# A change to a kernel

A Trainium2 kernel in Tile. Each change is traced through the code before it is run; then its result is given, and at the end why.

## The inputs

From the reference program:

~~~python
kernel_name = 'mk_adj_ffn_d2_adj_256_067d38'
~~~

The reference program's inputs, by name, type and shape:

~~~text
x: float32 [64, 256, 256]
adj: int32 [256, 256]
L0_gnn_W: float32 [256, 256]
L0_gnn_a: float32 [128]
L0_ffn_weight: float32 [256, 256]
L0_ffn_bias: float32 [256]
L1_gnn_W: float32 [256, 256]
L1_gnn_a: float32 [512, 1]
L1_ffn_router_w: float32 [8, 256]
L1_ffn_w1: float32 [8, 256, 256]
L1_ffn_b1: float32 [8, 256]
L1_ffn_w2: float32 [8, 256, 256]
L1_ffn_b2: float32 [8, 256]
~~~

## The kernel

This version passes the check below. Lines that stand in the diff are not repeated here, as marked.

~~~python
from contextlib import ExitStack, nullcontext
import concourse.bass as bass
import concourse.tile as tile
from concourse import mybir
from concourse._compat import with_exitstack
from concourse.masks import make_identity
F32 = mybir.dt.float32
I32 = mybir.dt.int32
AF = mybir.ActivationFunctionType
ALU = mybir.AluOpType
AX = mybir.AxisListType
P = 128
def rows_to_all(ap: bass.AP, n: int) -> bass.AP:
    return bass.AP(tensor=ap.tensor, offset=ap.offset, ap=[[0, P], [1, n]])
@with_exitstack
def kernel_body(
    ctx: ExitStack,
    tc: tile.TileContext,
    x: bass.AP,
    adj: bass.AP,
    w0: bass.AP,
    a0: bass.AP,
    wf: bass.AP,
    bf: bass.AP,
    w1g: bass.AP,
    a1g: bass.AP,
    router: bass.AP,
    w1: bass.AP,
    b1: bass.AP,
    w2: bass.AP,
    b2: bass.AP,
    out: bass.AP,
):
    nc = tc.nc
    B, N, D = x.shape
    E = router.shape[0]
    H = 4
# ... lines 38 to 77 stand in the diff
            for j in range(NT):
                nc.tensor.transpose(
                    pm[:, j, t * P : (t + 1) * P], mf[:, t, j * P : (j + 1) * P], ident
                )
# ... lines 82 to 87 stand in the diff
        for k in range(KT):
            nc.sync.dma_start(
# ... lines 90 to 98 stand in the diff
                    prod, wx[:, k, :, :d], av[:, s : s + 1, :].to_broadcast([P, heads, d])
                )
                nc.vector.tensor_reduce(wx[:, k, :, c : c + 1], prod, AX.X, ALU.add)
            nc.vector.tensor_scalar(
                wx[:, k, :, d + 1 : d + 2], wx[:, k, :, d + 1 : d + 2], 1.0 - slope, None,
                op0=ALU.mult,
            )
            nc.vector.tensor_scalar(
# ... lines 107 to 116 stand in the diff
    for t in range(KT):
        for k in range(KT):
            nc.tensor.transpose(
# ... lines 120 to 127 stand in the diff
    pr = psum.tile([P, KT, E], F32, tag="tr", name="pr")
    for k in range(KT):
        nc.tensor.transpose(pr[:, k, :], r_in[:, k * P : (k + 1) * P], ident[:E, :E])
# ... lines 131 to 139 stand in the diff
        )
        nc.scalar.dma_start(
            out=wt[:, C_W2:C_B1].rearrange("p (k f) -> p k f", k=KT),
            in_=w2[e].rearrange("(k p) f -> p k f", p=P),
        )
        nc.scalar.dma_start(out=wt[:, C_B1:C_B2], in_=b1[e].rearrange("(t p) -> p t", p=P))
        nc.scalar.dma_start(out=wt[:, C_B2:], in_=rows_to_all(b2[e], D))
        nc.scalar.dma_start(out=wpack[e], in_=wt)
    zero = const.tile([P, 2, D], F32, tag="zero", name="zero")
    nc.gpsimd.memset(zero, 0.0)
    xs_d, ys_d = [], []
    for i in range(2):
        xs = tc.dram_tile([SLOTS * P, D], F32, name=f"xs_{i}")
# ... lines 153 to 174 stand in the diff
    k128 = const.tile([P, NTG], F32, tag="k128", name="k128")
    nc.gpsimd.iota(
        k128, pattern=[[P, NTG]], base=0, channel_multiplier=0,
        allow_small_or_imprecise_dtypes=True,
    )
    jrow = const.tile([1, SLOTS], F32, tag="jrow", name="jrow")
    nc.gpsimd.iota(
# ... lines 182 to 252 stand in the diff
                        pv[:, h, :], z[:, j, t * P : (t + 1) * P], q[:, j, h, : d + 1],
# ... lines 254 to 330 stand in the diff
            [P] + shape, dt, tag=name, name=f"{name}_{g}", bufs=bufs
        )
        emb = em8[:, None, :].to_broadcast([P, nt, E])
        ohs, tops, lcur = [], [], lg
        for k in range(2):
            top = rt([nt], f"top{k}")
            nc.vector.tensor_reduce(top, lcur, AX.X, ALU.max)
            eq = rt([nt, E], "eq")
            nc.vector.tensor_tensor(
                eq, lcur, top[:, :, None].to_broadcast([P, nt, E]), ALU.is_equal
            )
            nc.vector.tensor_tensor(eq, eq, emb, ALU.mult)
            first = rt([nt], "first")
            nc.vector.tensor_reduce(first, eq, AX.X, ALU.min)
            oh = rt([nt, E], f"oh{k}")
            nc.vector.tensor_tensor(
                oh, emb, first[:, :, None].to_broadcast([P, nt, E]), ALU.is_equal
            )
            ohs.append(oh)
            tops.append(top)
            if k == 0:
# ... lines 352 to 357 stand in the diff
        wt0, wt1 = rt([nt], "wt0", 2), rt([nt], "wt1", 2)
# ... lines 359 to 373 stand in the diff
                run[:, e, :], ones[:, :nt], tot[:, e, :], 0.0, ALU.mult, ALU.add
            )
        over = rt([E, nt], "over")
        nc.vector.tensor_tensor(
            over, run[:, :, nt - 1 : nt].to_broadcast([P, E, nt]),
            k128[:, None, :nt].to_broadcast([P, E, nt]), ALU.is_gt,
        )
        tiles = rt([E], "tiles")
        nc.vector.tensor_reduce(tiles, over, AX.X, ALU.add)
        ends = rt([E], "ends")
        nc.vector.tensor_tensor_scan(ends, ones[:, :E], tiles, 0.0, ALU.mult, ALU.add)
        start = rt([E], "start")
        nc.vector.tensor_sub(start, ends, tiles)
        nc.vector.tensor_scalar(start, start, float(P), None, op0=ALU.mult)
# ... lines 388 to 393 stand in the diff
            pf32 = rt([nt], "pf32")
            nc.vector.tensor_reduce(pf32, ohs[k], AX.X, ALU.add)
# ... lines 396 to 407 stand in the diff
        nc.vector.tensor_copy(ei, ef)
        return pos, (wt0, wt1), ei
    def send(g, t, xn, pos):
        for k in range(2):
            d = nc.gpsimd.indirect_dma_start(
                out=xs_d[g % 2][:, :],
                out_offset=bass.IndirectOffsetOnAxis(ap=pos[k][:, t : t + 1], axis=0),
                in_=xn, in_offset=None,
            )
            tc.declare_no_dep(
                d.ins, group=f"send{g}", reason="the rows of a group are all different"
            )
            tc.add_to_no_dep_group(f"send{g}", d.ins)
    fetched = []
# ... lines 422 to 508 stand in the diff
]
_OUTS = [((64, 256, 256), "float32")]
def kernel(**inputs):
    import numpy as _np
    import concourse.bacc as _bacc
    import concourse.tile as _tile
    from concourse import mybir as _mybir
    from concourse.bass_utils import run_bass_kernel_spmd as _run
    nc = _bacc.Bacc("TRN2", target_bir_lowering=False, num_devices=1)
    arrays, args = {}, []
    for name in _INS:
        a = _np.ascontiguousarray(inputs[name])
        arrays[f"in_{name}_dram"] = a
        args.append(
            nc.dram_tensor(
                f"in_{name}_dram", a.shape, _mybir.dt.from_np(a.dtype), kind="ExternalInput"
            ).ap()
        )
    for i, (shape, dtype) in enumerate(_OUTS):
        dt = _mybir.dt.from_np(_np.dtype(dtype))
        args.append(nc.dram_tensor(f"out_{i}_dram", shape, dt, kind="ExternalOutput").ap())
    with _tile.TileContext(nc) as tc:
        kernel_body(tc, *args)
    r = _run(nc, [arrays], core_ids=[0])
    got = tuple(r.results[0][f"out_{i}_dram"] for i in range(len(_OUTS)))
    return got[0]
~~~

## The check

Each version is built for the chip and then run in the instruction-level simulator with its race detector on. The run must end, and the outputs must be finite and agree with the reference within bounds. A version can fail by a data race, a semaphore race, a deadlock, NaN or inf, wrong values, a read of memory that it has not written, or a refusal by the build. The simulator fills memory that was never written with NaN and refuses most reads of bytes that still belong to an earlier tile. Tile gives a tile its slot at its first write; tiles of one tag take their slots in the order in which the code first writes them, while other ready work may be reordered; a deadlock over slots is found when the kernel is built.

## Change 1, to the kernel above

~~~diff
--- before.py
+++ after.py
@@ -38,40 +38,42 @@
     HD = D // H
     KT = D // P
     NT = N // P
-    NPAIR = B // 2
-    TT = 2 * NT
-    TOK = 2 * N
     EPS = 1e-5
-    GROUPS = (9, 9, 8, 6)
-    assert sum(GROUPS) == NPAIR
-    NTG = max(GROUPS) * TT
+    SLOPE0, SLOPE1 = 0.2, 0.01
+    GROUPS = (8, 16, 16, 16, 8)
+    assert sum(GROUPS) == B
+    NTG = max(GROUPS) * NT
     SLOTS = 2 * NTG + E - 1
-    SLOPE0, SLOPE1 = 0.2, 0.01
+    TICKS = 3
     const = ctx.enter_context(tc.tile_pool(name="const", bufs=1))
     io = ctx.enter_context(tc.tile_pool(name="io", bufs=2))
     work = ctx.enter_context(tc.tile_pool(name="work", bufs=2))
-    head = ctx.enter_context(tc.tile_pool(name="head", bufs=4))
     small = ctx.enter_context(tc.tile_pool(name="small", bufs=4))
-    keep = ctx.enter_context(tc.tile_pool(name="keep", bufs=2))
+    keep = ctx.enter_context(tc.tile_pool(name="keep", bufs=1))
     psum = ctx.enter_context(tc.tile_pool(name="psum", bufs=2, space=bass.MemoryType.PSUM))
     x_rows = x.rearrange("b n d -> (b n) d")
     out_rows = out.rearrange("b n d -> (b n) d")
-    def load_pair(p):
-        t = io.tile([P, TT, D], F32, tag="xin", name=f"xin_{p}")
+    def load_batch(b):
+        t = io.tile([P, NT, D], F32, tag="xin", name=f"xin_{b}", bufs=6)
         nc.sync.dma_start(
-            out=t, in_=x_rows[p * TOK : (p + 1) * TOK, :].rearrange("(t p) d -> p t d", p=P)
+            out=t, in_=x_rows[b * N : (b + 1) * N, :].rearrange("(t p) d -> p t d", p=P)
         )
         return t
-    xin = {0: load_pair(0)}
+    AHEAD = 3
+    xin = {b: load_batch(b) for b in range(AHEAD)}
     ident = const.tile([P, P], F32, tag="ident", name="ident")
     make_identity(nc, ident)
+    ones = const.tile([P, P], F32, tag="ones", name="ones")
+    nc.vector.memset(ones, 1.0)
+    mean_w = const.tile([P, P], F32, tag="mean_w", name="mean_w")
+    nc.vector.memset(mean_w, 1.0 / D)
     mhalf = const.tile([P, NT], F32, tag="mhalf", name="mhalf")
     nc.vector.memset(mhalf, -0.5)
     adj_i = const.tile([P, NT, N], adj.dtype, tag="adj_i", name="adj_i")
     nc.sync.dma_start(out=adj_i, in_=adj.rearrange("(t p) j -> p t j", p=P))
     masks = []
     for layer, op in enumerate((ALU.is_gt, ALU.not_equal)):
-        mf = work.tile([P, NT, N], F32, tag="xnT", name=f"maskf{layer}")
+        mf = work.tile([P, NT, N], F32, tag="xT", name=f"maskf{layer}", bufs=4)
         nc.vector.tensor_scalar(mf, adj_i, 0.0, None, op0=op)
         pm = psum.tile([P, NT, N], F32, tag="tr", name="pm")
         for t in range(NT):
@@ -82,6 +84,12 @@
         m = const.tile([P, NT, N], F32, tag=f"mask{layer}", name=f"mask{layer}")
         nc.vector.tensor_copy(m, pm)
         masks.append(m)
+    def center(w, cols):
+        pc = psum.tile([P, cols], F32, tag="mm", name="pc", bufs=3)
+        for k in range(KT):
+            nc.tensor.matmul(pc, mean_w, w[:, k, :], start=(k == 0), stop=(k == KT - 1))
+        for k in range(KT):
+            nc.vector.tensor_sub(w[:, k, :], w[:, k, :], pc)
     def gnn_weights(w, a, heads, slope, name):
         d = D // heads
         wx = const.tile([P, KT, heads, d + 3], F32, tag=name, name=name)
@@ -90,9 +98,9 @@
                 out=wx[:, k, :, :d],
                 in_=w[k * P : (k + 1) * P, :].rearrange("p (h d) -> p h d", h=heads),
             )
-        av = const.tile([P, 2, d], F32, tag=name + "_a", name=name + "_a")
+        av = work.tile([P, 2, d], F32, tag="e", name=name + "_a")
         nc.sync.dma_start(out=av.rearrange("p s d -> p (s d)"), in_=rows_to_all(a, 2 * d))
-        prod = const.tile([P, heads, d], F32, tag=name + "_p", name=name + "_p")
+        prod = work.tile([P, heads, d], F32, tag="hp", name=name + "_p")
         for k in range(KT):
             for s, c in ((0, d + 1), (1, d)):
                 nc.vector.tensor_mul(
@@ -107,10 +115,12 @@
                 wx[:, k, :, d + 2 : d + 3], wx[:, k, :, d : d + 1], slope - 1.0, None,
                 op0=ALU.mult,
             )
-        return wx
+        flat = wx.rearrange("p k h c -> p k (h c)")
+        center(flat, heads * (d + 3))
+        return flat
     wx0 = gnn_weights(w0, a0, H, SLOPE0, "wx0")
     wx1 = gnn_weights(w1g, a1g, 1, SLOPE1, "wx1")
-    wf_in = const.tile([P, KT, D], F32, tag="wf_in", name="wf_in")
+    wf_in = work.tile([P, KT, D], F32, tag="xT", name="wf_in", bufs=4)
     nc.sync.dma_start(out=wf_in, in_=wf.rearrange("(t p) i -> p t i", p=P))
     wfT = const.tile([P, KT, D], F32, tag="wfT", name="wfT")
     pw = psum.tile([P, KT, D], F32, tag="tr", name="pw")
@@ -120,8 +130,10 @@
                 pw[:, k, t * P : (t + 1) * P], wf_in[:, t, k * P : (k + 1) * P], ident
             )
     nc.vector.tensor_copy(wfT, pw)
+    center(wfT, D)
     bias_f = const.tile([P, D], F32, tag="bias_f", name="bias_f")
     nc.sync.dma_start(out=bias_f, in_=rows_to_all(bf, D))
+    nc.vector.tensor_scalar(bias_f, bias_f, -1.0, None, op0=ALU.add)
     r_in = const.tile([E, D], F32, tag="r_in", name="r_in")
     nc.sync.dma_start(out=r_in, in_=router)
     rT = const.tile([P, KT, E], F32, tag="rT", name="rT")
@@ -131,9 +143,10 @@
     nc.vector.tensor_copy(rT, pr)
     C_W2, C_B1, C_B2 = KT * D, 2 * KT * D, 2 * KT * D + KT
     WROW = C_B2 + D
+    WBUFS = 5
     wpack = tc.dram_tile([E, P, WROW], F32, name="wpack")
     for e in range(E):
-        wt = io.tile([P, WROW], F32, tag="we", name=f"wt_{e}", bufs=4)
+        wt = io.tile([P, WROW], F32, tag="we", name=f"wt_{e}", bufs=WBUFS)
         nc.scalar.dma_start(
             out=wt[:, :C_W2].rearrange("p (k f) -> p k f", k=KT),
             in_=w1[e].rearrange("(k p) f -> p k f", p=P),
@@ -153,22 +166,18 @@
         ys_d.append(tc.dram_tile([SLOTS * P, D], F32, name=f"ys_{i}"))
         for s in range(0, SLOTS, 2):
             n = min(2, SLOTS - s)
-            nc.scalar.dma_start(
+            nc.gpsimd.dma_start(
                 out=xs[s * P : (s + n) * P, :].rearrange("(t p) d -> p t d", p=P),
                 in_=zero[:, :n, :],
             )
         xs_d.append(xs)
-    base_d = [
-        tc.dram_tile([n * TOK, D], F32, name=f"base_{g}") for g, n in enumerate(GROUPS)
-    ]
+    base_d = [tc.dram_tile([n * N, D], F32, name=f"base_{g}") for g, n in enumerate(GROUPS)]
     tri = const.tile([P, P], F32, tag="tri", name="tri")
     nc.gpsimd.memset(tri, 1.0)
     nc.gpsimd.affine_select(
         out=tri, in_=tri, pattern=[[1, P]], base=0, channel_multiplier=-1,
         compare_op=ALU.is_gt, fill=0.0,
     )
-    ones = const.tile([P, P], F32, tag="ones", name="ones")
-    nc.vector.memset(ones, 1.0)
     em8 = const.tile([P, E], F32, tag="em8", name="em8")
     for e in range(E):
         nc.vector.memset(em8[:, e : e + 1], float(e - E))
@@ -182,71 +191,72 @@
         jrow, pattern=[[1, SLOTS]], base=0, channel_multiplier=0,
         allow_small_or_imprecise_dtypes=True,
     )
-    def layernorm(src, pool=None, tag="xn", bufs=None):
+    def norm_stats(src):
         stats = small.tile([P, NT, 6], F32, tag="stats", name="stats")
-        mv = small.tile([P, NT, 2], F32, tag="mv", name="mv")
+        mv = small.tile([P, NT, 2], F32, tag="mv", name="mv", bufs=6)
         for t in range(NT):
             nc.vector.bn_stats(stats[:, t, :], src[:, t, :])
             nc.vector.bn_aggr(mv[:, t, :], stats[:, t, :])
-        rstd = small.tile([P, NT], F32, tag="rstd", name="rstd")
+        rstd = small.tile([P, NT], F32, tag="rstd", name="rstd", bufs=8)
         nc.gpsimd.tensor_scalar_add(rstd, mv[:, :, 1], EPS)
         nc.gpsimd.tensor_tensor(rstd, rstd, mhalf, ALU.pow)
-        xn = (pool or work).tile([P, NT, D], F32, tag=tag, name=tag, bufs=bufs)
-        for t in range(NT):
-            nc.vector.tensor_scalar(
-                xn[:, t, :], src[:, t, :], mv[:, t, 0:1], rstd[:, t : t + 1],
-                op0=ALU.subtract, op1=ALU.mult,
-            )
-        return xn
-    def transpose_tokens(xn, dst):
+        return mv, rstd
+    def transposed(src):
         pt = psum.tile([P, KT, N], F32, tag="tr", name="pt")
         for t in range(NT):
             for k in range(KT):
                 nc.tensor.transpose(
-                    pt[:, k, t * P : (t + 1) * P], xn[:, t, k * P : (k + 1) * P], ident
-                )
+                    pt[:, k, t * P : (t + 1) * P], src[:, t, k * P : (k + 1) * P], ident
+                )
+        dst = work.tile([P, KT, N], F32, tag="xT", name="xT", bufs=4)
         nc.scalar.copy(dst, pt)
-    def project(src, wx, heads):
+        return dst
+    def projected(xT, wx, heads, rstd):
         d = D // heads
-        xn = layernorm(src)
-        xnT = work.tile([P, KT, N], F32, tag="xnT", name="xnT")
-        transpose_tokens(xn, xnT)
-        q = work.tile([P, NT, heads, d + 3], F32, tag=f"q{heads}", name="q", bufs=3)
-        for t in range(NT):
-            pq = psum.tile([P, heads, d + 3], F32, tag="mm", name="pq")
+        pqs = []
+        for t in range(NT):
+            pq = psum.tile([P, heads, d + 3], F32, tag="mm", name="pq", bufs=3)
             for k in range(KT):
                 nc.tensor.matmul(
-                    pq.rearrange("p h c -> p (h c)"), xnT[:, k, t * P : (t + 1) * P],
-                    wx[:, k, :, :].rearrange("p h c -> p (h c)"),
+                    pq.rearrange("p h c -> p (h c)"), xT[:, k, t * P : (t + 1) * P], wx[:, k, :],
                     start=(k == 0), stop=(k == KT - 1),
                 )
-            nc.scalar.activation(q[:, t, :, d:], pq[:, :, d:], AF.Exp)
-            nc.vector.tensor_tensor(
-                q[:, t, :, :d], pq[:, :, :d],
-                q[:, t, :, d : d + 1].to_broadcast([P, heads, d]), ALU.mult,
+            pqs.append(pq)
+        q = work.tile([P, NT, heads, d + 3], F32, tag=f"q{heads}", name="q", bufs=3)
+        for t, pq in enumerate(pqs):
+            nc.scalar.activation(
+                q[:, t, :, d:], pq[:, :, d:], AF.Exp, scale=rstd[:, t : t + 1]
+            )
+        for t, pq in enumerate(pqs):
+            nc.vector.scalar_tensor_tensor(
+                q[:, t, :, :d], pq[:, :, :d], rstd[:, t : t + 1],
+                q[:, t, :, d : d + 1].to_broadcast([P, heads, d]), op0=ALU.mult, op1=ALU.mult,
             )
         return q
     def attention(q, heads, mask):
         d = D // heads
         probs = []
-        for h in range(heads):
-            pd = psum.tile([P, N], F32, tag="tr", name="pd")
-            for t in range(NT):
-                nc.tensor.transpose(
-                    pd[:, t * P : (t + 1) * P],
-                    q[:, t, h, d + 1 : d + 2].to_broadcast([P, P]), ident,
-                )
-            z = head.tile([P, NT, N], F32, tag="z", name="z", bufs=8)
-            for j in range(NT):
-                nc.vector.scalar_tensor_tensor(
-                    z[:, j, :], pd, q[:, j, h, d + 2 : d + 3], mask[:, j, :],
-                    op0=ALU.max, op1=ALU.mult,
-                )
-            probs.append(z)
-        yield
+        for h0 in range(0, heads, 2):
+            hs = range(h0, min(h0 + 2, heads))
+            pd = psum.tile([P, len(hs), N], F32, tag="tr", name="pd")
+            for i, h in enumerate(hs):
+                for t in range(NT):
+                    nc.tensor.transpose(
+                        pd[:, i, t * P : (t + 1) * P],
+                        q[:, t, h, d + 1 : d + 2].to_broadcast([P, P]), ident,
+                    )
+            for i, h in enumerate(hs):
+                z = work.tile([P, NT, N], F32, tag="z", name="z", bufs=8)
+                for j in range(NT):
+                    nc.vector.scalar_tensor_tensor(
+                        z[:, j, :], pd[:, i, :], q[:, j, h, d + 2 : d + 3], mask[:, j, :],
+                        op0=ALU.max, op1=ALU.mult,
+                    )
+                probs.append(z)
+            yield
         pvs = []
         for t in range(NT):
-            pv = psum.tile([P, heads, d + 1], F32, tag="mm", name="pv")
+            pv = psum.tile([P, heads, d + 1], F32, tag="mm", name="pv", bufs=3)
             for h, z in enumerate(probs):
                 for j in range(NT):
                     nc.tensor.matmul(
@@ -254,77 +264,91 @@
                         start=(j == 0), stop=(j == NT - 1),
                     )
             pvs.append(pv)
-        return pvs
-    def batch_layers(p, i, g, r0, xng, lg):
-        x0 = xin[p][:, i * NT : (i + 1) * NT, :]
-        q = project(x0, wx0, H)
-        yield
-        pvs = yield from attention(q, H, masks[0])
+        rinv = small.tile([P, NT, heads], F32, tag=f"rinv{heads}", name="rinv")
+        for t, pv in enumerate(pvs):
+            nc.vector.reciprocal(rinv[:, t, :, None], pv[:, :, d : d + 1])
+        return pvs, rinv
+    def batch_layers(b, g, r0, xng, lg):
+        x0 = xin.pop(b)
+        if b + AHEAD < B:
+            xin[b + AHEAD] = load_batch(b + AHEAD)
+        _, rstd = norm_stats(x0)
+        xT = transposed(x0)
+        yield
+        q = projected(xT, wx0, H, rstd)
+        yield
+        pvs, rinv = yield from attention(q, H, masks[0])
         hp = work.tile([P, NT, D], F32, tag="hp", name="hp")
         for t, pv in enumerate(pvs):
-            rinv = small.tile([P, H, 1], F32, tag="rinv", name="rinv")
-            nc.vector.reciprocal(rinv, pv[:, :, HD : HD + 1])
             nc.vector.tensor_tensor(
                 hp[:, t, :].rearrange("p (h d) -> p h d", h=H), pv[:, :, :HD],
-                rinv.to_broadcast([P, H, HD]), ALU.mult,
-            )
-        neg = work.tile([P, NT, D], F32, tag="neg", name="neg")
-        nc.vector.tensor_scalar_min(neg, hp, 0.0)
-        nc.scalar.activation(neg, neg, AF.Exp)
-        x1 = work.tile([P, NT, D], F32, tag="x1", name="x1")
+                rinv[:, t, :, None].to_broadcast([P, H, HD]), ALU.mult,
+            )
+        ex = work.tile([P, NT, D], F32, tag="e", name="e")
+        nc.scalar.activation(ex, hp, AF.Exp)
+        yield
+        x1 = work.tile([P, NT, D], F32, tag="x1", name="x1", bufs=2)
         nc.vector.scalar_tensor_tensor(x1, hp, 0.0, x0, op0=ALU.max, op1=ALU.add)
-        nc.vector.scalar_tensor_tensor(x1, neg, -1.0, x1, op0=ALU.add, op1=ALU.add)
-        xn = layernorm(x1)
-        yield
-        xnT = work.tile([P, KT, N], F32, tag="xnT", name="xnT")
-        transpose_tokens(xn, xnT)
-        nc.gpsimd.tensor_add(x1, x1, bias_f[:, None, :].to_broadcast([P, NT, D]))
-        pf = psum.tile([P, NT, D], F32, tag="mm", name="pf")
+        nc.vector.scalar_tensor_tensor(x1, ex, 1.0, x1, op0=ALU.min, op1=ALU.add)
+        _, rstd = norm_stats(x1)
+        yield
+        xT = transposed(x1)
+        x1b = work.tile([P, NT, D], F32, tag="x1b", name="x1b")
+        nc.gpsimd.tensor_add(x1b, x1, bias_f[:, None, :].to_broadcast([P, NT, D]))
+        yield
+        pf = psum.tile([P, NT, D], F32, tag="mm", name="pf", bufs=3)
         for t in range(NT):
             for k in range(KT):
                 nc.tensor.matmul(
-                    pf[:, t, :], xnT[:, k, t * P : (t + 1) * P], wfT[:, k, :],
+                    pf[:, t, :], xT[:, k, t * P : (t + 1) * P], wfT[:, k, :],
                     start=(k == 0), stop=(k == KT - 1),
                 )
-        x2 = work.tile([P, NT, D], F32, tag="x2", name="x2")
-        nc.vector.tensor_add(x2, pf, x1)
-        q = project(x2, wx1, 1)
-        pvs = yield from attention(q, 1, masks[1])
-        hp = work.tile([P, NT, D], F32, tag="hp", name="hp")
+        x2 = work.tile([P, NT, D], F32, tag="x2", name="x2", bufs=4)
+        for t in range(NT):
+            nc.vector.scalar_tensor_tensor(
+                x2[:, t, :], pf[:, t, :], rstd[:, t : t + 1], x1b[:, t, :],
+                op0=ALU.mult, op1=ALU.add,
+            )
+        yield
+        _, rstd = norm_stats(x2)
+        yield
+        xT = transposed(x2)
+        yield
+        q = projected(xT, wx1, 1, rstd)
+        yield
+        pvs, rinv = yield from attention(q, 1, masks[1])
+        rel = work.tile([P, NT, D], F32, tag="rel", name="rel")
         for t, pv in enumerate(pvs):
-            rinv = small.tile([P, 1], F32, tag="rinv1", name="rinv1")
-            nc.vector.reciprocal(rinv, pv[:, 0, D : D + 1])
+            nc.scalar.activation(
+                rel[:, t, :], pv[:, 0, :D], AF.Relu, scale=rinv[:, t, :]
+            )
+        nc.gpsimd.tensor_add(x2, x2, rel)
+        yield
+        mv, rstd = norm_stats(x2)
+        yield
+        xn = keep.tile([P, NT, D], F32, tag="xng", name="xng", bufs=XNG)
+        for t in range(NT):
             nc.vector.tensor_scalar(
-                hp[:, t, :], pv[:, 0, :D], rinv, 0.0, op0=ALU.mult, op1=ALU.max
-            )
-        nc.gpsimd.tensor_add(x2, x2, hp)
-        xn = layernorm(x2, keep, "xng", 2 * max(GROUPS) + 4)
+                xn[:, t, :], x2[:, t, :], mv[:, t, 0:1], rstd[:, t : t + 1],
+                op0=ALU.subtract, op1=ALU.mult,
+            )
         xng.append(xn)
-        xnT = work.tile([P, KT, N], F32, tag="xnT", name="xnT")
-        transpose_tokens(xn, xnT)
-        pl = psum.tile([P, NT, E], F32, tag="mm", name="pl")
-        for t in range(NT):
-            for k in range(KT):
-                nc.tensor.matmul(
-                    pl[:, t, :], xnT[:, k, t * P : (t + 1) * P], rT[:, k, :],
-                    start=(k == 0), stop=(k == KT - 1),
-                )
-        nc.vector.tensor_copy(lg, pl)
+        yield
+        xT = transposed(xn)
         nc.gpsimd.tensor_add(x2, x2, xn)
         nc.sync.dma_start(
             out=base_d[g][r0 * P : (r0 + NT) * P, :].rearrange("(t p) d -> p t d", p=P), in_=x2
         )
-    def layers(p, g, r0, xng, lg):
-        mine = [[], []]
-        steps = [
-            batch_layers(p, i, g, r0 + i * NT, mine[i],
-                         lg[:, r0 + i * NT : r0 + (i + 1) * NT, :])
-            for i in range(2)
-        ]
-        while steps:
-            steps = [s for s in steps if next(s, steps) is not steps]
-            yield
-        xng += mine[0] + mine[1]
+        yield
+        pl = psum.tile([P, NT, E], F32, tag="mm", name="pl", bufs=3)
+        for t in range(NT):
+            for k in range(KT):
+                nc.tensor.matmul(
+                    pl[:, t, :], xT[:, k, t * P : (t + 1) * P], rT[:, k, :],
+                    start=(k == 0), stop=(k == KT - 1),
+                )
+        nc.vector.tensor_copy(lg[:, r0 : r0 + NT, :], pl)
+    XNG = max(GROUPS) + 5
     def dispatch(g, nt, lg):
         S = 2 * nt + E - 1
         rt = lambda shape, name, bufs=1, dt=F32: keep.tile(
@@ -352,6 +376,16 @@
                 l2 = rt([nt, E], "l2")
                 nc.vector.scalar_tensor_tensor(l2, oh, -3.0e38, lg, op0=ALU.mult, op1=ALU.add)
                 lcur = l2
+        m = rt([E, nt], "m")
+        nc.vector.tensor_tensor(m.rearrange("p e t -> p t e"), ohs[0], ohs[1], ALU.add)
+        mf = m.rearrange("p e t -> p (e t)")
+        pp = psum.tile([P, 2, E, nt], F32, tag="tr", name="pp")
+        nc.tensor.matmul(pp[:, 0].rearrange("p e t -> p (e t)"), tri, mf, start=True, stop=True)
+        nc.tensor.matmul(pp[:, 1].rearrange("p e t -> p (e t)"), ones, mf, start=True, stop=True)
+        both = rt([2, E, nt], "both")
+        nc.vector.tensor_copy(both, pp)
+        pre, tot = both[:, 0], both[:, 1]
+        yield
         ed = rt([nt], "ed")
         nc.vector.tensor_sub(ed, tops[1], tops[0])
         nc.scalar.activation(ed, ed, AF.Exp)
@@ -359,15 +393,6 @@
         nc.vector.tensor_scalar(wt0, ed, 1.0, None, op0=ALU.add)
         nc.vector.reciprocal(wt0, wt0)
         nc.vector.tensor_mul(wt1, ed, wt0)
-        m = rt([E, nt], "m")
-        nc.vector.tensor_tensor(m.rearrange("p e t -> p t e"), ohs[0], ohs[1], ALU.add)
-        mf = m.rearrange("p e t -> p (e t)")
-        pre = psum.tile([P, E, nt], F32, tag="tr", name="pre")
-        nc.tensor.matmul(pre.rearrange("p e t -> p (e t)"), tri, mf, start=True, stop=True)
-        ptot = psum.tile([P, E, nt], F32, tag="mm", name="ptot")
-        nc.tensor.matmul(ptot.rearrange("p e t -> p (e t)"), ones, mf, start=True, stop=True)
-        tot = rt([E, nt], "tot")
-        nc.vector.tensor_copy(tot, ptot)
         run = rt([E, nt], "run")
         for e in range(E):
             nc.vector.tensor_tensor_scan(
@@ -388,6 +413,7 @@
         nc.vector.tensor_sub(run, run, tot)
         nc.vector.tensor_add(run, run, pre)
         nc.vector.tensor_add(run, run, start[:, :, None].to_broadcast([P, E, nt]))
+        yield
         pos = []
         for k in range(2):
             nc.vector.tensor_tensor(ohs[k], ohs[k], run.rearrange("p e t -> p t e"), ALU.mult)
@@ -396,12 +422,12 @@
             pi = rt([nt], f"pos{k}", 2, I32)
             nc.vector.tensor_copy(pi, pf32)
             pos.append(pi)
-        own = keep.tile([1, S, E], F32, tag="own", name=f"own_{g}", bufs=1)
+        own = keep.tile([1, S, E], F32, tag="own", name=f"own_{g}")
         nc.vector.tensor_tensor(
             own, ends[0:1, None, :].to_broadcast([1, S, E]),
             jrow[:, :S, None].to_broadcast([1, S, E]), ALU.is_le,
         )
-        ef = keep.tile([1, S], F32, tag="ef", name=f"ef_{g}", bufs=1)
+        ef = keep.tile([1, S], F32, tag="ef", name=f"ef_{g}")
         nc.vector.tensor_reduce(ef, own, AX.X, ALU.add)
         nc.vector.tensor_scalar(ef, ef, float(E - 1), None, op0=ALU.min)
         ei = keep.tile([1, S], I32, tag="ei", name=f"ei_{g}", bufs=2)
@@ -422,87 +448,126 @@
     def slot(g, j, ei):
         with tc.issue_after(fetched[-1]) if fetched else nullcontext():
             e = nc.sync.value_load(ei[0:1, j : j + 1], min_val=0, max_val=E - 1)
-        we = io.tile([P, WROW], F32, tag="we", name="we", bufs=4)
-        fetch = nc.sync.dma_start(out=we, in_=wpack[bass.ds(e, 1), :, :].rearrange("e p c -> (e p) c"))
+        we = io.tile([P, WROW], F32, tag="we", name="we", bufs=WBUFS)
+        fetch = nc.sync.dma_start(
+            out=we, in_=wpack[bass.ds(e, 1), :, :].rearrange("e p c -> (e p) c")
+        )
         fetched.append(fetch.ins)
-        xr = io.tile([P, D], F32, tag="xr", name="xr", bufs=4)
+        xr = io.tile([P, D], F32, tag="xr", name="xr", bufs=WBUFS)
         nc.sync.dma_start(out=xr, in_=xs_d[g % 2][j * P : (j + 1) * P, :])
-        px = psum.tile([P, KT, P], F32, tag="px", name="px", bufs=1)
+        yield
+        yield
+        px = psum.tile([P, KT, P], F32, tag="tr", name="px")
         for k in range(KT):
             nc.tensor.transpose(px[:, k, :], xr[:, k * P : (k + 1) * P], ident)
-        xT = work.tile([P, KT, P], F32, tag="xT", name="xT")
-        nc.vector.tensor_copy(xT, px)
-        ph = psum.tile([P, KT, P], F32, tag="ph", name="ph", bufs=2)
+        xT = work.tile([P, KT, P], F32, tag="sT", name="sT", bufs=4)
+        nc.scalar.copy(xT, px)
+        yield
+        ph = psum.tile([P, KT, P], F32, tag="sl", name="ph", bufs=3)
         for f in range(KT):
             for k in range(KT):
                 nc.tensor.matmul(
                     ph[:, f, :], we[:, k * D + f * P : k * D + (f + 1) * P], xT[:, k, :],
                     start=(k == 0), stop=(k == KT - 1),
                 )
-        hT = work.tile([P, KT, P], F32, tag="hT", name="hT", bufs=3)
+        hT = work.tile([P, KT, P], F32, tag="hT", name="hT", bufs=4)
         for f in range(KT):
             nc.scalar.activation(
                 hT[:, f, :], ph[:, f, :], AF.Gelu, bias=we[:, C_B1 + f : C_B1 + f + 1]
             )
-        py = psum.tile([P, D], F32, tag="py", name="py", bufs=1)
+        yield
+        py = psum.tile([P, D], F32, tag="sl", name="py", bufs=3)
         for f in range(KT):
             nc.tensor.matmul(
                 py, hT[:, f, :], we[:, C_W2 + f * D : C_W2 + (f + 1) * D],
                 start=(f == 0), stop=(f == KT - 1),
             )
-        y = io.tile([P, D], F32, tag="y", name="y", bufs=4)
+        y = io.tile([P, D], F32, tag="y", name="y", bufs=3)
         nc.vector.tensor_add(y, py, we[:, C_B2:])
         nc.sync.dma_start(out=ys_d[g % 2][j * P : (j + 1) * P, :], in_=y)
     def combine(g, row0, t, pos, wts):
-        o = io.tile([P, D], F32, tag="o", name="o", bufs=6)
+        o = io.tile([P, D], F32, tag="o", name="o", bufs=3)
         nc.sync.dma_start(out=o, in_=base_d[g][t * P : (t + 1) * P, :])
+        yks = []
         for k in range(2):
-            yk = io.tile([P, D], F32, tag=f"yk{k}", name=f"yk{k}", bufs=6)
+            yk = io.tile([P, D], F32, tag=f"yk{k}", name=f"yk{k}", bufs=4)
             nc.gpsimd.indirect_dma_start(
                 out=yk, out_offset=None, in_=ys_d[g % 2][:, :],
                 in_offset=bass.IndirectOffsetOnAxis(ap=pos[k][:, t : t + 1], axis=0),
             )
+            yks.append(yk)
+        yield
+        yield
+        for k, yk in enumerate(yks):
             nc.vector.scalar_tensor_tensor(
                 o, yk, wts[k][:, t : t + 1], o, op0=ALU.mult, op1=ALU.add
             )
         nc.sync.dma_start(out=out_rows[row0 + t * P : row0 + (t + 1) * P, :], in_=o)
-    def background(g, row0, nt, xng, routed):
-        pos, wts, ei = routed
+    class Rate:
+        def __init__(self):
+            self.jobs, self.credit, self.rate = [], 0.0, 0.0
+        def add(self, jobs, steps):
+            self.jobs += jobs
+            self.rate = len(self.jobs) / max(steps, 1)
+        def start(self):
+            self.credit = min(self.credit + self.rate, 4.0)
+            while self.jobs and self.credit >= 1.0:
+                self.credit -= 1.0
+                yield self.jobs.pop(0)
+            if not self.jobs:
+                self.credit = 0.0
+    active = []
+    slots, merges = Rate(), Rate()
+    def group_tail(g, row0, nt, xng, lg):
+        pos, wts, ei = yield from dispatch(g, nt, lg)
+        yield
         for t in range(nt):
             send(g, t, xng[t // NT][:, t % NT, :], pos)
+            if t % 3 == 2:
+                yield
+        yield
+        last = g + 1 == len(GROUPS)
+        n = 2 * nt + E - 1
+        steps = n / 2 if last else max(TICKS * GROUPS[g + 1] - 6, n / 3)
+        slots.add([lambda j=j: slot(g, j, ei) for j in range(n)], steps)
+        while len(slots.jobs):
             yield
-        for j in range(2 * nt + E - 1):
-            slot(g, j, ei)
+        for _ in range(5):
             yield
-        for t in range(nt):
-            combine(g, row0, t, pos, wts)
-            yield
-    STEPS = 5
-    behind, left = iter(()), 0
-    p = 0
-    for g, npair in enumerate(GROUPS):
-        nt = npair * TT
-        row0 = p * TOK
-        lg = keep.tile([P, nt, E], F32, tag="lg", name=f"lg_{g}")
-        xng = []
-        steps_left = npair * STEPS
-        for q in range(npair):
-            if p + 1 < NPAIR:
-                xin[p + 1] = load_pair(p + 1)
-            for _ in layers(p, g, q * TT, xng, lg):
-                n = -(-left // max(steps_left, 1))
-                steps_left -= 1
-                for _ in range(n):
-                    next(behind, None)
-                left -= n
-            p += 1
-        for _ in behind:
-            pass
-        routed = dispatch(g, nt, lg)
-        behind = background(g, row0, nt, xng, routed)
-        left = 4 * nt + E - 1
-    for _ in behind:
-        pass
+        merges.add(
+            [lambda t=t: combine(g, row0, t, pos, wts) for t in range(nt)],
+            nt / 2 if last else nt,
+        )
+    def run_group_batches():
+        b = 0
+        for g, nb in enumerate(GROUPS):
+            nt = nb * NT
+            lg = keep.tile([P, nt, E], F32, tag="lg", name=f"lg_{g}", bufs=2)
+            xng = []
+            for i in range(nb):
+                def job(b=b, g=g, i=i, nb=nb, nt=nt, lg=lg, xng=xng):
+                    yield from batch_layers(b, g, i * NT, xng, lg)
+                    if i == nb - 1:
+                        active.append(group_tail(g, (b - nb + 1) * N, nt, xng, lg))
+                yield job()
+                b += 1
+    batches = run_group_batches()
+    step = 0
+    more = True
+    while more or active or slots.jobs or merges.jobs:
+        if step % TICKS == 0 and more:
+            nxt = next(batches, None)
+            more = nxt is not None
+            if more:
+                active.append(nxt)
+        for job in slots.start():
+            active.append(job())
+        for job in merges.start():
+            active.append(job())
+        for job in list(active):
+            if next(job, active) is active:
+                active.remove(job)
+        step += 1
 _INS = [
     "x", "adj", "L0_gnn_W", "L0_gnn_a", "L0_ffn_weight", "L0_ffn_bias", "L1_gnn_W", "L1_gnn_a",
     "L1_ffn_router_w", "L1_ffn_w1", "L1_ffn_b1", "L1_ffn_w2", "L1_ffn_b2",
~~~

### Trace

1. Hunks, in order.
- Header: `GROUPS = (8, 16, 16, 16, 8)`, counted in batches; `AHEAD = 3`; `xin` bufs 6; new `ones` and `mean_w`; `maskf` moves to tag `xT`.
- Weights: `center`, PSUM tag `mm` bufs 3; `av`, `prod` and `wf_in` borrow tags `e`, `hp`, `xT`; `bias_f` gets -1.
- `wpack` staging: `we` with 5 slots. The zero fill of `xs` moves to gpsimd.
- Batch: `norm_stats`, `transposed`, `projected`, `attention`, `batch_layers`, cut into yields; `xng` has 21 slots.
- Dispatch: `pp`/`both` replace `pre`/`ptot`; two yields.
- `slot` and `combine` become generators; PSUM tags `tr`, `mm`, `sl` (2, 3, 3).
- Driver: `Rate`, `group_tail` and a step loop replace the old per-group drain.

2. Arithmetic of `center`. It gives `pc` the column mean over both k tiles, and both matmuls precede the subtracts. Since (x - mean)·rstd @ W equals rstd·(x @ (W - column mean)), the projections without normalised input are right. ELU: min(exp(h),1) + max(h,0) - 1, with the -1 in `bias_f`. The norm of x1 does not notice a constant shift, and x1b restores it. Closed.

3. PSUM. Largest tiles: `pt`, `pd` and `pf` hold 512 fp32, one 2 KiB bank; `pp` with E = 8 (as `em8` suggests) and nt = 32 also holds 512. 2 + 3 + 3 = 8 banks. Each `mm`, `tr` and `sl` tile is filled and evacuated within one yield segment, `pqs` and `pvs` needing two of three. No bank is held over a yield.

4. SBUF bytes per partition, D = N = 256, E = 8, four-byte `adj`, rounded to 32. const 19104. io: 12288 + 5×5152 + 5120 + 3072 + 3072 + 8192 = 57504. work: xT 8192, e 4096, hp 4096, q4 6432, q1 6240, z 16384, x1 4096, x1b 4096, x2 8192, rel 4096, sT 4096, hT 4096 = 74112. small 960. keep: xng 43008, lg 2048, dispatch tiles about 14112 = 59168. Total 210848 against about 212992 (the Trainium skill's SBUF page gives roughly 208 KiB usable). It fits by about 2 KiB on the printed tiles.

5. Batch segments. Sixteen yields make 17 segments; batch b runs segment s at step 3b + s. `xT` is written in segments 0, 6, 9 and 15, all in one step, and read one step later: four tiles, four slots. `x2` lives from segment 7 to 15: three live, four slots. `xin` b dies at segment 5: at most five live of six. `z`: at most five of eight. None runs over.

6. `xng`: is 21 enough? Sends begin four steps after the group's last batch ends, three tokens-tiles per step, while new `xng` tiles come every third step. At most about 18 are live. Enough.

7. Group ends. The last batches are 7, 23, 39, 55, 63, so T = 3b + 16 = 37, 85, 133, 181, 205. The tail runs from T+1. `dispatch` takes T+1 to T+3; `pos` is written at T+3. With nt = 32 sends take T+4 to T+14 and `slots.add` runs at T+15; with nt = 16 it runs at T+10.

8. Group 2, by hand. `slots.add` at 148 with 71 jobs over 42 steps; the list empties at step 190 (or 191 by rounding). Five yields later, at 195, `merges.add` puts 32 jobs at rate 1. `combine(2, t)` starts at 196 + t: t = 0 at 196, t = 16 at 212, t = 31 at 227.

9. Group 3. `slots.add` at 196, steps = max(18, 71/3), rate 3. From 197 to 215 it starts 57 jobs, leaving 14.

10. Group 4. `slots.add` at 215 makes 14 + 39 = 53 jobs over 19.5 steps, rate about 2.72. From 216 the running totals are 2, 5, 8, 10, 13, 16, so `slot(4, 0)` starts at step 221. Its `ys_d` write stands after four yields: step 225.

11. Question: does that write collide with group 2's gathers? `ys_d[g % 2]` is the same DRAM tile for g = 2 and g = 4. In the code's order `slot(4, 0)` writes rows 0 to 127 of `ys_d[0]` at step 225, while `combine(2, 30)` and `combine(2, 31)` issue `in_=ys_d[g % 2][:, :]` at 226 and 227. Those gathers therefore come after group 4's writes in the program, and Tile makes them depend on those writes. Even if they ran, they would read group 4's rows.

12. Would they run? `pos` has two slots: `rt([nt], f"pos{k}", 2, I32)`. The `pos` of group 4 is first written at step 208 while the tiles of groups 2 and 3 still have readers to come. Group 2's tile is released only after `combine(2, 31)`. That gather waits for `slot(4, 0)`'s `y` DMA; that waits for `xr`, read from `xs_d[0]`; that read follows the sends of group 4; those use `pos` of group 4 as `out_offset`. So `pos` of group 4 waits for itself.

13. Could group 3's `pos` slot break the circle? Its readers are `combine(3, ·)`, which come after all of `combine(2, ·)` in `merges`. Their `yk0`/`yk1` tiles are first written in code order, behind the blocked `yk` tile of `combine(2, 30)`, so they cannot overtake. `wt0`/`wt1`, with two slots, are tied the same way: group 2's are read by the final `scalar_tensor_tensor` of its combines.

14. Other pairs. `combine(1, ·)` starts its last job near 179, while `slot(3, 0)` starts at 197: clear. Group 0 against group 2 is further apart. Only the short last group catches up. `send(4)` against `slot(2)` reads of `xs_d[0]`: those ended before 196. A one-step rounding shift in step 8 only lengthens the overlap.

15. Weighing. The arithmetic, PSUM, space and batch slots hold. The certain fault is the order of group 4's `ys_d[0]` writes before the last group 2 gathers. On its own it would give wrong values, but the two-slot `pos` and `wt` tiles close it into a cycle, which is met first, when the kernel is scheduled. The forecast is a deadlock over slots.

Verdict before the run: it deadlocks (chance of passing: 8 in 100).

### Result

The version deadlocked.

~~~text
DeadlockException: Deadlock detected!
Tile wt0_4_20165 (needed by I-20167, InstTensorScalarPtr from kernel.py::393) is waiting for a slot of tag 'wt0' of pool 'keep' (bufs=2); all of that tag's slots are held by wt0_2_11770, wt0_3_17588.
Tile pf32_4_20288 (needed by I-20289, InstTensorReduce from kernel.py::421) is waiting for a slot of tag 'pf32' of pool 'keep' (bufs=1); all of that tag's slots are held by pf32_4_20283.
Tile pos0_4_20285 (needed by I-20286, InstTensorCopy from kernel.py::423) is waiting for a slot of tag 'pos0' of pool 'keep' (bufs=2); all of that tag's slots are held by pos0_2_11923, pos0_3_17739.
Tile we_21916 (needed by I-21917, InstDMACopy from kernel.py::452) is waiting for a slot of tag 'we' (without tag= or offset=, a tile's tag is its name) of pool 'io' (bufs=5); all of that tag's slots are held by we_21789, we_21802, we_21815, we_21890, we_21903.
Tile o_22518 (needed by I-22519, InstDMACopy from kernel.py::490) is waiting for a slot of tag 'o' (without tag= or offset=, a tile's tag is its name) of pool 'io' (bufs=3); all of that tag's slots are held by o_22223, o_22311, o_22414.
If the tiles on a line above must be live at the same time, raise bufs= for their tag or give some of them another tag.
  line 595, in kernel: with _tile.TileContext(nc) as tc:
~~~

## Trying a fix

Steps 11 to 13 found it: `wt0_4_20165` and `pos0_4_20285` wait on group 2's tiles, whose last combines read `ys_d[0]` after `slot(4, 0)` writes it. A third `ys` tile removes that edge without pacing changes; two `pos` slots then only delay.

~~~diff
--- before.py
+++ after.py
@@ -172,4 +172,5 @@
             )
         xs_d.append(xs)
+    ys_d.append(tc.dram_tile([SLOTS * P, D], F32, name="ys_2"))
     base_d = [tc.dram_tile([n * N, D], F32, name=f"base_{g}") for g, n in enumerate(GROUPS)]
     tri = const.tile([P, P], F32, tag="tri", name="tri")
@@ -485,5 +486,5 @@
         y = io.tile([P, D], F32, tag="y", name="y", bufs=3)
         nc.vector.tensor_add(y, py, we[:, C_B2:])
-        nc.sync.dma_start(out=ys_d[g % 2][j * P : (j + 1) * P, :], in_=y)
+        nc.sync.dma_start(out=ys_d[g % 3][j * P : (j + 1) * P, :], in_=y)
     def combine(g, row0, t, pos, wts):
         o = io.tile([P, D], F32, tag="o", name="o", bufs=3)
@@ -493,5 +494,5 @@
             yk = io.tile([P, D], F32, tag=f"yk{k}", name=f"yk{k}", bufs=4)
             nc.gpsimd.indirect_dma_start(
-                out=yk, out_offset=None, in_=ys_d[g % 2][:, :],
+                out=yk, out_offset=None, in_=ys_d[g % 3][:, :],
                 in_offset=bass.IndirectOffsetOnAxis(ap=pos[k][:, t : t + 1], axis=0),
             )
~~~

Group 4 now writes `ys_1`, last read by group 1's combines near step 180; group 3 reuses `ys_0` long after group 0. Group 2's gathers no longer follow group 4, so `pos` and `wt` free up. SBUF is unchanged. Group 4's dispatch still waits for combines later in the code, which needs reordering; the deadlock may also have hidden a numerical or race fault. A pass is likely. Chance of passing: 82 in 100.

The patched version passed the check.

The run confirms that a third `ys` tile removes the deadlock and that the outputs agree, with two slots kept for `pos` and `wt`; the patched version was not run on a chip. The patch cures the fault: group 4 now writes another tile than the one group 2's last gathers read. It costs one more DRAM tile, and group 4's `pos` still waits for group 2's last gathers, since `pos` keeps two slots. Delaying group 4's `slots.add` until group 2's merges have been issued is another place for a cure; no run shown tried it.

## Why change 1 failed

By the rules that the check states, a tile takes its slot at first write, and tiles of one tag keep code order; other work may be reordered, but not across a data dependency. So a two-slot tag may wait for reads later in the code, as long as those reads do not depend on the waiting tile. Before the change, `for _ in behind:` drained each group's slots and combines before the next `dispatch`.

On a chip. The build stops while the instructions are being ordered, so no program exists and nothing reaches a chip.

The trace in hindsight. The forecast of a deadlock was right. Steps 11 and 12 decided it, and the cycle is the real one.

Step 11 names only "`combine(2, 30)` and `combine(2, 31)`"; by its own numbers `combine(2, 29)` at step 225 also follows the write, because `slot(4, 0)` stands earlier in `active`.

Step 8's "t = 31 at 227" is likely 228: the `o` spacings 88, 103 and 104 fit 2, 3 and 3 new slots at steps 226 to 228. Step 14 allowed that slip; with it `combine(2, 28)` falls on step 225 and follows the write too.

Step 1 calls `ones` new; the change only moves it up.

Step 11's "Even if they ran, they would read group 4's rows" and step 15's "On its own it would give wrong values" claim too much. A gather goes wrong only where `pos` names a row already rewritten. Late token tiles sit late in each expert's run, so that depends on the routing. No run shown tested it, and the patched version removes the question.

Step 15 also counts `wt` among the tiles that close the cycle, but the sends read `pos` and the slots read `ei`. So `wt0_4` only waits beside it.

Step 4's space doubt is settled: the patched version adds only a DRAM tile, and it builds. The counts rest on E = 8.

To carry over. When groups share buffers by `g % n`, step the driver to see whether group g+n's first write falls before group g's last read of the same buffer in code order. If it does, a read that covers the written bytes depends on that write and may find rows already rewritten. If a tile needed for that write can also get its slot only after that read, the two wait for each other and the build finds a deadlock.
